# Second staging place, in the idle half of the output buffer, for the first batch's W block sums, with its own store semaphore

A Trainium2 kernel in raw Bass, reviewed for correctness before it was run.

## The reference

~~~python
import numpy as np
import jax
import jax.numpy as jnp
def _softmax(x, axis=-1):
    return jax.nn.softmax(x, axis=axis)
def _gelu(x):
    return jax.nn.gelu(x, approximate=True)
def _silu(x):
    return jax.nn.silu(x)
def _sigmoid(x):
    return jax.nn.sigmoid(x)
def _layernorm(x, axis=-1, eps=1e-05):
    m = jnp.mean(x, axis=axis, keepdims=True)
    v = jnp.var(x, axis=axis, keepdims=True)
    return (x - m) / jnp.sqrt(v + eps)
def _scatter_add(tgt, idx, src, axis=0):
    return tgt.at[idx].add(src)
def _segment_sum(src, seg, n):
    return jax.ops.segment_sum(src, seg, n)
kernel_name = 'mk_cond_resid_d2_seqx_r2_091e92'
def setup_inputs(seed: int=0):
    np.random.seed(seed)
    _w = jnp.asarray
    def _rec_inputs():
        import jax
        import jax.numpy as jnp
        _rk = jax.random.key(seed)
        x = -7.109e-05 + 0.9999 * jax.random.normal(jax.random.fold_in(_rk, 1), (8, 512, 2048), jnp.float32)
        _lenS = 512 - jax.random.randint(jax.random.fold_in(_rk, 7), (8,), 0, max(1, 512 // 4) + 1, jnp.int32)
        _lenS2 = 512 - jax.random.randint(jax.random.fold_in(_rk, 8), (8,), 0, max(1, 512 // 4) + 1, jnp.int32)
        itok_B_4_50 = jax.random.randint(jax.random.fold_in(_rk, 11), (8,), 4, 51, jnp.int32)
        itok_B_0_7 = jax.random.randint(jax.random.fold_in(_rk, 12), (8,), 0, 8, jnp.int32)
        return (x, itok_B_4_50, itok_B_0_7)
    x, itok_B_4_50, itok_B_0_7 = _rec_inputs()
    def _L0_cond_setup():
        import jax, jax.numpy as jnp
        import numpy as np
        RANK = 16
        ALPHA = 16.0
        SCALING = ALPHA / RANK
        key = jax.random.key(seed)
        k1, k2, k3, k4 = jax.random.split(key, 4)
        batch, n_tok, d_in, d_out, n_adapters, rank = (8, 1024, 2048, 2048, 64, RANK)
        x = jax.random.normal(k1, (batch, n_tok, d_in), dtype=jnp.float32)
        A = jax.random.normal(k2, (n_adapters, d_out, rank), dtype=jnp.float32) * 0.02
        B = jax.random.normal(k3, (n_adapters, rank, d_in), dtype=jnp.float32)
        adapter_ids = jax.random.randint(k4, (batch,), 0, n_adapters, dtype=jnp.int32)
        return {'x': x, 'A': A, 'B': B, 'adapter_ids': adapter_ids}
    _L0_cond_all = _L0_cond_setup()
    _L0_cond_in = {k: v for k, v in _L0_cond_all.items() if k in ('A', 'B')}
    del _L0_cond_all
    def _L1_cond_setup():
        import jax, jax.numpy as jnp
        import numpy as np
        TOP_K = 2
        LANG_BIAS = 5.0
        SCALING = 32.0 / 16.0
        LANGUAGE_PAD_ID = -1
        key = jax.random.key(seed)
        ks = jax.random.split(key, 6)
        B, T, D, O, E, R = (4, 1024, 2048, 2048, 8, 16)
        x = jax.random.normal(ks[0], (B, T, D), dtype=jnp.float32)
        language_ids = jax.random.randint(ks[1], (B,), 0, E).astype(jnp.int64)
        W = jax.random.normal(ks[2], (O, D), dtype=jnp.float32) * (1.0 / np.sqrt(D))
        Wr = jax.random.normal(ks[3], (E, D), dtype=jnp.float32) * (1.0 / np.sqrt(D))
        A = jax.random.normal(ks[4], (E, R, D), dtype=jnp.float32) * (1.0 / np.sqrt(D))
        Bm = jax.random.normal(ks[5], (O, R), dtype=jnp.float32) * 0.0
        Bm = jnp.broadcast_to(Bm, (E, O, R)) + jax.random.normal(ks[5], (E, O, R), dtype=jnp.float32) * 0.02
        return {'x': x, 'language_ids': language_ids, 'W': W, 'Wr': Wr, 'A': A, 'B': Bm}
    _L1_cond_all = _L1_cond_setup()
    _L1_cond_in = {k: v for k, v in _L1_cond_all.items() if k in ('W', 'Wr', 'A', 'B')}
    del _L1_cond_all
    return {'x': x, 'itok_B_4_50': itok_B_4_50, 'itok_B_0_7': itok_B_0_7, 'L0_cond_A': _L0_cond_in['A'], 'L0_cond_B': _L0_cond_in['B'], 'L1_cond_W': _L1_cond_in['W'], 'L1_cond_Wr': _L1_cond_in['Wr'], 'L1_cond_A': _L1_cond_in['A'], 'L1_cond_B': _L1_cond_in['B']}
def reference(x, itok_B_4_50, itok_B_0_7, L0_cond_A, L0_cond_B, L1_cond_W, L1_cond_Wr, L1_cond_A, L1_cond_B):
    import jax
    import jax.numpy as jnp
    def _L0_cond_ref(x, A, B, adapter_ids):
        import jax, jax.numpy as jnp
        import numpy as np
        RANK = 16
        ALPHA = 16.0
        SCALING = ALPHA / RANK
        B_req = B[adapter_ids]
        A_req = A[adapter_ids]
        Bx = jnp.einsum('bni,bri->bnr', x, B_req)
        out = jnp.einsum('bnr,bor->bno', Bx, A_req)
        return out * SCALING
    def _L1_cond_ref(x, language_ids, W, Wr, A, B):
        import jax, jax.numpy as jnp
        import numpy as np
        TOP_K = 2
        LANG_BIAS = 5.0
        SCALING = 32.0 / 16.0
        LANGUAGE_PAD_ID = -1
        base = jnp.einsum('btd,od->bto', x, W)
        E = Wr.shape[0]
        logits = jnp.einsum('btd,ed->bte', x.astype(jnp.float32), Wr.astype(jnp.float32))
        expert_targets = language_ids
        valid = expert_targets >= 0
        tgt = jnp.where(valid, expert_targets, 0)
        bias = jax.nn.one_hot(tgt, E, dtype=logits.dtype) * LANG_BIAS
        bias = jnp.where(valid[:, None], bias, 0.0)
        logits = logits + bias[:, None, :]
        topw, topi = jax.lax.top_k(logits, TOP_K)
        weights = jax.nn.softmax(topw, axis=-1)
        gates = jnp.sum(jax.nn.one_hot(topi, E, dtype=weights.dtype) * weights[..., None], axis=-2)
        gates = gates.astype(x.dtype)
        h = jnp.einsum('btd,erd->bter', x, A)
        lora_out = jnp.einsum('bter,bte,eor->bto', h, gates, B)
        return base + SCALING * lora_out
    x = x + _L0_cond_ref(x, L0_cond_A, L0_cond_B, itok_B_4_50)
    x = x + _L1_cond_ref(x, itok_B_0_7, L1_cond_W, L1_cond_Wr, L1_cond_A, L1_cond_B)
    return x
_drawn_inputs = setup_inputs
def setup_inputs(seed=0):
    import zlib
    import numpy as np
    out = dict(_drawn_inputs(seed))
    spreads = {}
    factors = {}
    for name, (base, spread) in spreads.items():
        noise = np.random.default_rng([zlib.crc32(name.encode()), seed]).standard_normal(out[name].shape)
        drawn = base * np.exp(spread * noise) if base else spread * noise
        out[name] = jnp.asarray(drawn.astype(out[name].dtype))
    for name, factor in factors.items():
        out[name] = (out[name] * factor).astype(out[name].dtype)
    return out
~~~

## The kernel before

This version passed the check below.

Parts that the change does not touch are left out, as marked.

~~~python
import concourse.bass as bass
from concourse import mybir
from contextlib import ExitStack
def adapted_moe_lora_kernel(nc, x, adapter_ids, language_ids, A0, B0, W, Wr, A, Bm, out):
    f32, f32r, i32, u32 = mybir.dt.float32, mybir.dt.float32r, mybir.dt.int32, mybir.dt.uint32
    ALU = mybir.AluOpType
    ACT = mybir.ActivationFunctionType
    P = 128
    NB, T, D = x.shape
    NAD, _, R = A0.shape
    E = Wr.shape[0]
    LANG_BIAS, SCALING = 5.0, 2.0
    KT = D // P
    TT = T // P
    ER = E * R
    NAUX = ER + E
    AW = NAUX + R
    ES = E + R
    LOW = 256
    CW = 512
    HT = T // 2
    HK = KT // 2
    HO = D // 2
    KP = HK // 2
    AG = D + NAUX
    assert NB * R == P and ER == P and KT == 16 and TT == 4 and D == 4 * CW
    NI = 7
    LORA = {1: (0, 0), 3: (1, 1), 4: (1, 2), 6: (0, 1)}
    PLAN = []
# ... lines 30 to 35 left out
    SLOT_OF = {unit: i for i, unit in enumerate(PLAN)}
    UNIT_AT = [SLOT_OF[product, 0, 0] for product in range(NI)]
    SLOTS0, SLOTS = 36, len(PLAN)
    RING, RAWS = 3, 4
    SR = 6
    t_scr = nc.dram_tensor("t_scr", (NI, 2, KP, P, 2, CW), f32, kind="Internal").ap()
    a_scr = nc.dram_tensor("a_scr", (2, P, AG), f32, kind="Internal").ap()
    b0_scr = nc.dram_tensor("b0_scr", (P, KT, 2, P), f32, kind="Internal").ap()
    bt_scr = nc.dram_tensor("bt_scr", (P, 3, HO), f32, kind="Internal").ap()
# ... lines 45 to 52 left out
    LAST = pair_of(NB, 0)
# ... lines 54 to 58 left out
    USED = [0]
# ... lines 60 to 63 left out
    BUFS = [(0, 1, 2, 3, None), (0, 1, 2, 3, 4), (5, 6, 0, 2, 3)]
# ... lines 65 to 68 left out
    with ctx:
        def sem(name):
            return ctx.enter_context(nc.semaphore(name))
        def sb(name, shape, dt, c=ctx):
            return c.enter_context(nc.sbuf_tensor(name, shape, dt))
# ... lines 74 to 79 left out
        xst = sb("xst", [P, 2, 2, CW], f32)
        ost = sb("ost", [P, 4, CW], f32)
        s1 = ExitStack()
        bt = sb("bt", [P, D], f32, s1)
# ... lines 84 to 96 left out
        ix = sb("ix", [P, TT, E], u32)
        ixf = sb("ixf", [P, TT, 2], f32)
        df = sb("df", [P, TT], f32)
        ex = sb("ex", [P, TT], f32)
        den = sb("den", [P, TT], f32)
        wt2 = sb("wt2", [P, TT, 2], f32)
        oh = sb("oh", [P, TT, 2, E], f32)
        ohw = sb("ohw", [P, TT, 2, E], f32)
        gate = sb("gate", [P, TT, E], f32)
        tst = sb("tst", [P, 4, HT], f32)
        hg = auxl[:, :, 0:ER]
        pb = ctx.enter_context(nc.psum_tensor("pb", [P, 8, CW], f32))
        ids = sb("ids", [1, NB], i32)
        lid = sb("lid", [P, NB], i32)
        lidf = sb("lidf", [P, NB], f32)
        ioi = sb("ioi", [P, E], i32)
        s2 = ExitStack()
        an = sb("an", [P, D], f32, s2)
        wrn = sb("wrn", [P, D], f32, s2)
        b0n = sb("b0n", [P, D], f32, s2)
        a0t = sb("a0t", [P, D], f32, s2)
        a0h = sb("a0h", [P, KT, P], f32r, s2)
        a0n = sb("a0n", [P, NB, KT, R], f32, s2)
        b0h = sb("b0h", [P, KT, P], f32, s2)
        xah0 = sb("xah0", [P, 2, 2, HT], f32r, s2)
        xal0 = sb("xal0", [P, 2, 2, HT], f32r, s2)
        a0l = sb("a0l", [P, KT, P], f32r, s2)
        a0p = sb("a0p", [P, KT, NB, R], f32, s2)
        b0l = sb("b0l", [P, KT, P], f32, s2)
        s2.close()
        wh = sb("wh", [P, RING, 2, CW], f32r)
        wl = sb("wl", [P, RING, 2, CW], f32r)
        s3 = ExitStack()
        xh0 = sb("xh0", [P, HK, 4, HT], f32r, s3)
        xl0 = sb("xl0", [P, HK, 4, HT], f32r, s3)
        s3.close()
        pool_b = sb("pool_b", [P, 3, HK, HT], f32)
        u3 = sb("u3", [P, 2, 2, CW], f32)
        sh = sb("sh", [P, SR, 2, HT], f32r)
        sl = sb("sl", [P, SR, 2, HT], f32r)
        u2 = sb("u2", [P, 2, 2, CW], f32)
        bn = ost[:, :, :].rearrange("p t n -> p (t n)").rearrange("p (e j r) -> p e j r", e=E, j=KT)
        bnj = xst[:, :, :, :].rearrange("p a t n -> p (a t n)").rearrange("p (j n) -> p j n", j=KT)
        arh = a0n[:, :, :, :].rearrange("p b j r -> p (b j r)")
        arl = a0p[:, :, :, :].rearrange("p j b r -> p (j b r)")
        gxl, gx = late[:, 0:NAUX], late[:, 256:256 + NAUX]
        gs = [late[:, 512 + 256 * s:512 + 256 * s + NAUX] for s in range(2)]
        def quarter(b, q):
            n = BUFS[b][q]
            return pool_a[:, n, :, :] if n < 4 else pool_b[:, n - 4, :, :]
        def two(b, q, kp):
            return quarter(b, q)[:, 2 * kp:2 * kp + 2, :].rearrange("p k t -> p (k t)")
        def four(b, q, half):
            return quarter(b, q)[:, 4 * half:4 * half + 4, :].rearrange("p k t -> p (k t)")
        c_pool, c_lang, c_ap, c_aph, c_apl, c_bp, c_bph, c_bpl = (
            sem(n) for n in ("c_pool", "c_lang", "c_ap", "c_aph", "c_apl", "c_bp", "c_bph", "c_bpl"))
        c_a0p, c_at, c_ac, c_ah, c_al, c_arh, c_ar = (
            sem(n) for n in ("c_a0p", "c_at", "c_ac", "c_ah", "c_al", "c_arh", "c_ar"))
        c_gm, c_gx, c_gh, c_bnj, c_bt, c_btc = (sem(n) for n in ("c_gm", "c_gx", "c_gh", "c_bnj", "c_bt", "c_btc"))
        d_ids, d_lid, d_wr, d_b0, d_a0, d_bn, d_w2 = (
            sem(n) for n in ("d_ids", "d_lid", "d_wr", "d_b0", "d_a0", "d_bn", "d_w2"))
        d_a = [sem(f"d_an{n}") for n in range(2)]
        d_b0s, d_as, d_gs, d_bt, d_btd, d_ar, d_ag, d_bc = (
            sem(n) for n in ("d_b0s", "d_as", "d_gs", "d_bt", "d_btd", "d_ar", "d_ag", "d_bc"))
        d_x0 = [sem(f"d_x0{n}") for n in range(4)]
        d_x = [sem(f"d_x{n}") for n in range(2)]
        d_raw = [sem(f"d_raw{n}") for n in range(RAWS)]
        d_ts, d_bs = sem("d_ts"), [sem(f"d_bs{n}") for n in range(2)]
        d_ost = [sem(f"d_ost{c}") for c in range(2)]
        d_u2 = [sem(f"d_u2{c}") for c in range(2)]
        d_u3 = [sem(f"d_u3{c}") for c in range(2)]
        c_x0 = [sem(f"c_x0{n}") for n in range(2)]
        c_tr, c_xc, c_xh, c_xl, c_ax = (sem(n) for n in ("c_tr", "c_xc", "c_xh", "c_xl", "c_ax"))
        c_dl, c_x1, c_h0, c_l0, c_add = (sem(n) for n in ("c_dl", "c_x1", "c_h0", "c_l0", "c_add"))
        c_sph, c_spl, c_wh, c_wl, c_used = (sem(n) for n in ("c_sph", "c_spl", "c_wh", "c_wl", "c_used"))
        c_wt, c_wc, c_id, c_t = (sem(n) for n in ("c_wt", "c_wc", "c_id", "c_t"))
        c_sum, c_eva, c_evd = (sem(n) for n in ("c_sum", "c_eva", "c_evd"))
        c_gp, c_ga, c_gd = (sem(n) for n in ("c_gp", "c_ga", "c_gd"))
        GP, GA, GD = 3, 7, 27
        def sum_of(b, product, c):
            return TT * TT + (b - 1) * 2 * NI + 2 * product + c + 1
        EVD_AT = {1: 1, 2: 3, 3: 5, 4: 7, 5: 9, 6: 13}
        def evd_of(b, product, c):
            return 8 + (b - 1) * 14 + EVD_AT[product] + (2 * c if product == 5 else c)
        def eva_of(b, product, c):
            return 8 + (b - 1) * 2 + c + 1
        def wait_evacuated(e, b, product, c):
            if b == 0:
                e.wait_ge(c_evd, 7 + c)
                e.wait_ge(c_eva, 7 + c)
            elif product == 0:
                e.wait_ge(c_eva, eva_of(b, product, c))
            else:
                e.wait_ge(c_evd, evd_of(b, product, c) + (product == 5))
        def wait_used(e, g):
            b, i = place(g)
            if not ends_sum(b, i):
                e.wait_ge(c_used, USED[g + 1])
            elif b == 0:
                e.wait_ge(c_sum, 4 * (i // 9) + 4)
            else:
                e.wait_ge(c_sum, sum_of(b, PLAN[i][0], PLAN[i][1]))
        x_v = x.rearrange("b (a t p) n -> b a p t n", a=2, p=P)
        def x_place(n, m):
            return xst[:, m % 2, :, :] if n or m % 4 < 2 else ost[:, 2 * (m % 2):2 * (m % 2) + 2, :]
        x_b = x.rearrange("b (h v j) (c k a i) -> b h c k a j v i", h=2, j=32, c=4, k=4, a=4)
        def x_block(m):
            return xst[:, m % 2, :, :].rearrange("p t n -> p (t n)").rearrange("p (v k i) -> p v k i", v=8, k=4)
        def x_turn(e, n, u):
            q, kp = x_unit(u)
            m = u // 2
            if u % 2 == 0:
                e.wait_ge(d_x[m % 2], 64 + 256 * (4 * (n - 2) + m // 2 + 1))
            if kp == 0:
                b = n - 1
                if q < 2:
                    if n == 2:
                        wait_used(e, SLOTS0 - 1)
                    else:
                        e.wait_ge(c_spl, split_of(b - 1, 6, 3) + 1)
                else:
                    e.wait_ge(c_spl, split_of(b, q, 3) + 1)
                    e.wait_ge(c_add, 8 * b)
            e.transpose(two(n, q, kp).rearrange("p (k v j) -> p v k j", k=2, v=8),
                        x_block(m)[:, :, u % 2 * 2:u % 2 * 2 + 2, :]).then_inc(c_xc, 1)
        def x_load(e, n, m, parts=range(4)):
            half, cols = m // 4, m % 4
            if n == 0:
                if m >= 4:
                    e.wait_ge(c_tr, 2 * m - 6)
            elif n == 1 and m < 2:
                e.wait_ge(c_bt, 4)
            elif n == 1 or (n == 2 and m < 2):
                if 0 in parts:
                    e.wait_ge(c_tr, 16 * n + 2 * m - 2)
# ... lines 232 to 298 left out
        def x_lo(e, n, u):
            q, kp = x_unit(u)
            e.wait_ge(c_xh, 16 * n + u + 1)
            e.tensor_tensor(out=x_low(n, u).rearrange("p k t -> p (k t)"), in0=two(n, q, kp),
                            in1=x_high(n, u).rearrange("p k t -> p (k t)").bitcast(f32), op=ALU.subtract)\
             .then_inc(c_xl, 1)
        def aux_bank(n, half):
# ... lines 306 to 332 left out
        def aux_sum(e, n, half):
            e.wait_ge(c_ga, GA * n + half + 1)
            bank = aux_bank(n, half)
            e.tensor_tensor(out=aux[:, 2 * half:2 * half + 2, :], in0=pb[:, bank:bank + 2, 0:AW],
                            in1=auxl[:, 2 * half:2 * half + 2, :], op=ALU.add).then_inc(c_gd, 1)
        def bx_hi(e, n):
            e.wait_ge(c_gd, GD * n + 2)
            e.copy(st48[:, :, 0:R].bitcast(f32r), aux[:, :, NAUX:AW]).then_inc(c_ga, 1)
            e.copy(st48[:, :, 2 * R:3 * R].bitcast(f32r), aux[:, :, NAUX:AW]).then_inc(c_ga, 1)
        def bx_lo(e, n):
            e.wait_ge(c_ga, GA * n + 4)
            e.tensor_tensor(out=st48[:, :, R:2 * R], in0=aux[:, :, NAUX:AW], in1=st48[:, :, 0:R], op=ALU.subtract)\
             .then_inc(c_gd, 1)
        def bx_transpose(e, n):
# ... lines 347 to 368 left out
        def aux_final(e, n):
            e.wait_ge(c_gp, GP * n + 2)
            for m in range(2):
                e.tensor_tensor(out=aux[:, 2 * m:2 * m + 2, 0:NAUX], in0=aux[:, 2 * m:2 * m + 2, 0:NAUX],
                                in1=pb[:, 4 + m, 0:2 * NAUX].rearrange("p (t n) -> p t n", t=2), op=ALU.add)\
                 .then_inc(c_gd, 1)
        def top_two(e, n):
            e.wait_ge(c_gd, GD * n + 5)
            e.tensor_tensor(out=lg[:, :, :], in0=aux[:, :, ER:NAUX],
                            in1=bias[:, n:n + 1, :].to_broadcast([P, TT, E]), op=ALU.add).then_inc(c_gd, 1)
            e.wait_ge(c_gd, GD * n + 6)
            for t in range(TT):
                e.max(mx[:, t, :], lg[:, t, :]).then_inc(c_gd, 1)
            e.wait_ge(c_gd, GD * n + 10)
            e.tensor_tensor(out=df[:, :], in0=mx[:, :, 1], in1=mx[:, :, 0], op=ALU.subtract).then_inc(c_gd, 1)
            for t in range(TT):
                e.max_index(ix[:, t, :], mx[:, t, :], lg[:, t, :]).then_inc(c_gd, 1)
# ... lines 386 to 388 left out
        def gate_weights(e, n):
            e.wait_ge(c_gd, GD * n + 15)
            e.tensor_copy(ixf[:, :, :], ix[:, :, 0:2]).then_inc(c_gd, 1)
            e.wait_ge(c_ga, GA * n + 6)
            e.tensor_scalar(den[:, :], ex[:, :], 1.0 / SCALING, 1.0 / SCALING, ALU.mult, ALU.add).then_inc(c_gd, 1)
            e.wait_ge(c_gd, GD * n + 16)
            e.tensor_tensor(out=oh[:, :, :, :], in0=iota[:, :].unsqueeze(1).unsqueeze(1).to_broadcast([P, TT, 2, E]),
# ... lines 396 to 404 left out
        def gated(e, n):
            e.wait_ge(c_gd, GD * n + 21)
            e.tensor_tensor(out=gate[:, :, :], in0=ohw[:, :, 0, :], in1=ohw[:, :, 1, :], op=ALU.add).then_inc(c_gd, 1)
            e.wait_ge(c_gd, GD * n + 22)
            for t in range(TT):
# ... lines 410 to 426 left out
        def hg_lo(e, n):
            e.wait_ge(c_ga, GA * n + 7)
            e.tensor_tensor(out=hgl[:, :], in0=pb[:, 6, :], in1=hgh[:, :].bitcast(f32), op=ALU.subtract)\
             .then_inc(c_gd, 1)
        def delta_unit(n, u):
# ... lines 432 to 458 left out
        def adapt(e, n, u):
            q, kp = delta_unit(n, u)
            e.wait_ge(c_dl, 16 * n + u + 1)
            e.tensor_tensor(out=two(n, q, kp), in0=two(n, q, kp), in1=pb[:, delta_bank(n, u), :], op=ALU.add)\
             .then_inc(c_x1, 1)
        def first_hi(e, u):
# ... lines 465 to 476 left out
        def first_lo(e, u):
            q, kp = delta_unit(0, u)
            e.wait_ge(c_h0, u + 1)
            e.tensor_tensor(out=xl0[:, 2 * kp:2 * kp + 2, q, :], in0=quarter(0, q)[:, 2 * kp:2 * kp + 2, :],
                            in1=xh0[:, 2 * kp:2 * kp + 2, q, :].bitcast(f32), op=ALU.subtract).then_inc(c_l0, 1)
        def add_s1(e, b, half):
            e.wait_ge(c_x1, 16 * b + 16)
            if b == 1:
                wait_used(e, SLOTS0 - 1)
            else:
                e.wait_ge(c_spl, split_of(b - 1, 4, 3) + 1)
            e.tensor_tensor(out=four(b, 4, half), in0=four(b, 2, half), in1=four(b, 3, half), op=ALU.add)\
             .then_inc(c_add, 1)
        def add_s3(e, b, half):
            e.wait_ge(c_add, 8 * (b - 1) + 2)
            e.tensor_tensor(out=four(b, 2, half), in0=four(b, 0, half), in1=four(b, 2, half), op=ALU.subtract)\
             .then_inc(c_add, 1)
        def add_s2(e, b, half):
            e.wait_ge(c_add, 8 * (b - 1) + 4)
            e.wait_ge(c_spl, split_of(b, 0, 3) + 1)
            e.tensor_tensor(out=four(b, 0, half), in0=four(b, 4, half), in1=four(b, 0, half), op=ALU.subtract)\
             .then_inc(c_add, 1)
        def add_s4(e, b, half):
            e.wait_ge(c_add, 8 * (b - 1) + 6)
            e.wait_ge(c_spl, split_of(b, 1, 3) + 1)
            e.tensor_tensor(out=four(b, 1, half), in0=four(b, 1, half), in1=four(b, 0, half), op=ALU.subtract)\
             .then_inc(c_add, 1)
        SUM_QUARTER = (0, 1, 0, 2, 3, 4, 1)
        SUM_READY = {2: 4, 3: 2, 5: 0, 6: 6}
# ... lines 506 to 519 left out
        def sum_lo(e, b, product, kp):
            h = split_of(b, product, kp)
            e.wait_ge(c_sph, h + 1)
            e.tensor_tensor(out=sl[:, h % SR, :, :].rearrange("p k t -> p (k t)"), in0=two(b, SUM_QUARTER[product], kp),
                            in1=sh[:, h % SR, :, :].rearrange("p k t -> p (k t)").bitcast(f32), op=ALU.subtract)\
             .then_inc(c_spl, 1)
        def w_number(g):
# ... lines 527 to 531 left out
        def raw_before(s):
            return raw_in(SLOTS0 - 2 + s) if s < 2 else 0
        def raw_landed(e, g):
            if g == 2:
                e.wait_ge(d_w2, 64)
            else:
                e.wait_ge(d_raw[raw_place(g)], raw_in(g))
        raw_w = W.rearrange("(w c j p) (h k n) -> c k w p j h n", w=2, c=4, j=2, p=P, h=2, k=HK)
        def w_raw(g):
            place = wrn[:, 0:2 * CW] if g == 2 else raw[:, raw_place(g), :, :].rearrange("p a n -> p (a n)")
            return place.rearrange("p (j h n) -> p j h n", j=4, h=2)
        def w_kept(g):
            return raw[:, 2 + w_number(g) % 2, :, :]
        def first_load(e, g):
            c, k = divmod(g, 9)
            if g == 2:
                e.wait_ge(c_ap, 3)
            elif g == 9:
                e.wait_ge(c_wt, 2 * w_number(6) + 2)
            elif g >= 3:
                before = {3: 0, 4: 1, 8: 7}.get(g, g - 2)
                if before % 9 == 8:
                    e.wait_ge(c_wl, before + 1)
                else:
                    e.wait_ge(c_wt, 2 * w_number(before) + 2)
            if g == 8:
                e.wait_ge(d_bt, 16)
            landed = d_w2 if g == 2 else d_raw[raw_place(g)]
            for w in range(2):
                if k == 8:
                    e.dma_start(raw[:, g % 2, 0, w * HT:(w + 1) * HT], bt_scr[:, w, c * HT:(c + 1) * HT])\
                     .then_inc(landed, 16)
                else:
                    for h in range(2):
                        e.dma_start(w_raw(g)[:, 2 * w:2 * w + 2, h, :], raw_w[c, k, w, :, :, h, :])\
                         .then_inc(landed, 16)
        def add_identity(e, g):
            c, k = divmod(g, 9)
            if k // 2 != c:
                return
            raw_landed(e, g)
            for h in range(2):
                block = w_raw(g)[:, 2 * h + k % 2, h, :]
                e.tensor_tensor(out=block, in0=block, in1=ident[:, :], op=ALU.add).then_inc(c_id, 1)
        def w_transpose(e, g, h):
            c, k = divmod(g, 9)
            w = w_number(g)
            if h == 0:
                raw_landed(e, g)
                if k // 2 == c:
                    e.wait_ge(c_id, 4 * c + 2 * (k % 2) + 2)
            if w or h:
                e.wait_ge(c_wc, 2 * w + h)
            else:
                wait_kept(e, 0, 15)
            for j in range(4):
                last = e.transpose(pb[:, 7, j * P:(j + 1) * P], w_raw(g)[:, j, h, :], ident[:, :])
            last.then_inc(c_wt, 1)
        def w_keep(e, g, h):
            w = w_number(g)
            if h == 0 and w >= 2:
                before = g - 2 - (g % 9 < 2)
                e.wait_ge(c_wl, before + 1)
                e.wait_ge(c_t, 4 * w - 4)
                e.wait_ge(d_bs[w % 2], 32 * (w // 2))
            e.wait_ge(c_wt, 2 * w + h + 1)
            e.copy(w_kept(g)[:, h, :], pb[:, 7, :]).then_inc(c_wc, 1)
        def w_sums(e, g):
            w = w_number(g)
            b11, b12 = w_kept(g)[:, 0, 0:HT], w_kept(g)[:, 0, HT:CW]
            b21, b22 = w_kept(g)[:, 1, 0:HT], w_kept(g)[:, 1, HT:CW]
            e.wait_ge(c_wc, 2 * w + 2)
            if w:
                e.wait_ge(d_ts, 16 * w)
            e.tensor_tensor(out=tst[:, 1, :], in0=b22, in1=b12, op=ALU.subtract).then_inc(c_t, 1)
            e.tensor_tensor(out=tst[:, 3, :], in0=b12, in1=b11, op=ALU.subtract).then_inc(c_t, 1)
            e.wait_ge(c_t, 4 * w + 1)
            e.tensor_tensor(out=tst[:, 0, :], in0=tst[:, 1, :], in1=b11, op=ALU.add).then_inc(c_t, 1)
            e.wait_ge(c_t, 4 * w + 3)
            e.tensor_tensor(out=tst[:, 2, :], in0=b21, in1=tst[:, 0, :], op=ALU.subtract).then_inc(c_t, 1)
        def w_place(g, first, n):
            c, k = divmod(g, 9)
            return t_scr[first:first + n, c // 2, k // 2, :, k % 2, c % 2 * HT:(c % 2 + 1) * HT].rearrange("i p n -> p i n")
        def w_store(e, g):
            w = w_number(g)
            e.wait_ge(c_wc, 2 * w + 2)
            e.dma_start(w_place(g, 0, 2), w_kept(g)[:, :, 0:HT]).then_inc(d_bs[w % 2], 16)
            e.dma_start(w_place(g, 6, 1), w_kept(g)[:, 1:2, HT:CW]).then_inc(d_bs[w % 2], 16)
        def w_sums_store(e, g):
            w = w_number(g)
            e.wait_ge(c_t, 4 * w + 4)
            e.dma_start(w_place(g, 2, 4), tst[:, :, :]).then_inc(d_ts, 16)
        def pair_load(e, g):
            b, i = place(g)
            s = (g - SLOTS0) % RAWS
            if g >= SLOTS0 + RAWS:
                e.wait_ge(c_wl, g - RAWS + 1)
                if g == SLOTS0 + RAWS:
                    e.wait_ge(d_ts, 16 * 32)
            elif s == 0:
                e.wait_ge(c_wt, 64)
                for m in range(2):
                    e.wait_ge(d_bs[m], 32 * 8)
            elif s == 1:
                e.wait_ge(c_wl, SLOTS0)
            else:
                e.wait_ge(c_wl, SLOTS0 - 4 + s)
                e.wait_ge(c_t, 4 * (28 + s + 1))
                e.wait_ge(d_bs[s - 2], 32 * 16)
            product, c, kp = PLAN[i]
            if c is None:
                if g == SLOTS0 + SLOT_OF[1, None, None]:
                    e.wait_ge(d_btd, 16)
                source = bt_scr[:, LORA[product][1], :].rearrange("p (c n) -> p c n", c=2)
            else:
                source = t_scr[product, c, kp]
            e.dma_start(raw[:, s, :, :], source).then_inc(d_raw[s], 16)
        def pair_source(g):
            b, i = place(g)
            if b:
                return raw[:, (g - SLOTS0) % RAWS, :, :].rearrange("p a n -> p (a n)")
            return raw[:, g % 2, 0, :] if i % 9 == 8 else w_kept(g).rearrange("p a n -> p (a n)")
        def pair_split(t, g):
            n = CW if g < SLOTS0 and g % 9 == 8 else 2 * CW
            return t[:, g % RING, :, :].rearrange("p a n -> p (a n)")[:, 0:n]
        def pair_hi(e, g):
            b, i = place(g)
            if b:
                s = (g - SLOTS0) % RAWS
                e.wait_ge(d_raw[s], raw_before(s) + 16 * ((g - SLOTS0) // RAWS + 1))
            elif i % 9 == 8:
                raw_landed(e, g)
            else:
                e.wait_ge(c_wc, 2 * w_number(g) + 2)
            if g >= RING:
                wait_used(e, g - RING)
            e.copy(pair_split(wh, g), pair_source(g)).then_inc(c_wh, 1)
        def pair_lo(e, g):
            e.wait_ge(c_wh, g + 1)
            e.tensor_tensor(out=pair_split(wl, g), in0=pair_source(g), in1=pair_split(wh, g).bitcast(f32),
                            op=ALU.subtract).then_inc(c_wl, 1)
        def three_products(e, o, h, l, g, k, start, stop):
            e.matmul(o, h, wh[:, g % RING, k, :], start=start, stop=False)
            e.matmul(o, h, wl[:, g % RING, k, :], start=False, stop=False)
            return e.matmul(o, l, wh[:, g % RING, k, :], start=False, stop=stop)
        def first_products(e, i, h):
            c, k = divmod(i, 9)
            if h == 0:
                e.wait_ge(c_wl, i + 1)
            if c == 0 and k % 2 == 0:
                e.wait_ge(c_l0, 2 * k + 2 + 2 * h)
            for t in range(TT):
                if c and k == 0 and h == 0:
                    e.wait_ge((c_evd, c_eva)[t % 2], 2 * c - 1 + t // 2)
                toks = slice(t % 2 * P, (t % 2 + 1) * P)
                q = t // 2 * 2 + h
                last = three_products(e, pb[:, t, :], xh0[:, k, q, toks], xl0[:, k, q, toks], i, h,
                                      k == 0 and h == 0, False)
            if h == 1:
                last.then_inc(c_used, 1)
        def first_gated(e, i):
            e.wait_ge(c_wl, i + 1)
            if i == 8:
                e.wait_ge(c_gd, GD)
            for t in range(TT):
                toks = slice(t * P, (t + 1) * P)
                three_products(e, pb[:, t, :], hgh[:, toks], hgl[:, toks], i, 0, False, True).then_inc(c_sum, 1)
        def first_evacuate(e, c, t):
            e.wait_ge(c_sum, 4 * c + t + 1)
            if c:
                e.wait_ge(d_ost[t // 2], 32 * c)
            if t % 2:
                e.copy(ost[:, t, :], pb[:, t, :]).then_inc(c_eva, 1)
            else:
                e.tensor_copy(ost[:, t, :], pb[:, t, :]).then_inc(c_evd, 1)
        def first_store(e, c, t):
            e.wait_ge((c_evd, c_eva)[t % 2], 2 * c + 1 + t // 2)
            e.dma_start(out[0, t * P:(t + 1) * P, :].rearrange("p (w c n) -> p w c n", w=2, c=4)[:, :, c, :],
                        ost[:, t, :].rearrange("p (w n) -> p w n", w=2)).then_inc(d_ost[t // 2], 16)
        def products(e, b, i):
            g = pair_of(b, i)
            product, c, kp = PLAN[i]
            h = split_of(b, product, kp)
            e.wait_ge(c_wl, g + 1)
            if c == 0:
                e.wait_ge(c_spl, h + 1)
            first = kp == 0 and (c == 0 or product not in LORA)
            if first and product:
                wait_evacuated(e, b, product - 1, c)
            elif first:
                wait_evacuated(e, b - 1, NI - 1, c)
            end = ends_sum(b, i)
            for k in range(2):
                for t in range(2):
                    toks = slice(t * P, (t + 1) * P)
                    last = three_products(e, pb[:, 2 * c + t, :], sh[:, h % SR, k, toks], sl[:, h % SR, k, toks], g, k,
                                          first and k == 0, end and k == 1)
            if end:
                last.then_inc(c_sum, 1)
            else:
                last.then_inc(c_used, 1)
        def gated_products(e, b, i):
            g = pair_of(b, i)
            product = PLAN[i][0]
            half = LORA[product][0]
            e.wait_ge(c_wl, g + 1)
            if product == 1:
                e.wait_ge(c_gd, GD * (b + 1))
            for c in range(2):
                if c:
                    wait_evacuated(e, b, product - 1, c)
                for t in range(2):
                    toks = slice((2 * half + t) * P, (2 * half + t + 1) * P)
                    last = three_products(e, pb[:, 2 * c + t, :], hgh[:, toks], hgl[:, toks], g, c,
                                          c == 1, c == 0)
                if c == 0:
                    last.then_inc(c_sum, 1)
            last.then_inc(c_used, 1)
        def acc(c):
            return pb[:, 2 * c:2 * c + 2, :]
        def keep_sum(e, b, c):
            e.wait_ge(c_sum, sum_of(b, 0, c))
            if b > 1:
                e.wait_ge(d_u2[c], 16 * (b - 1))
            e.copy(u2[:, c, :, :], acc(c)).then_inc(c_eva, 1)
        def add_sum(e, b, product, c):
            e.wait_ge(c_sum, sum_of(b, product, c))
            if product == 1:
                e.wait_ge(c_eva, eva_of(b, 0, c))
                e.wait_ge(d_ost[c], 128 + 32 * (b - 1))
                e.tensor_tensor(out=ost[:, 2 * c:2 * c + 2, :], in0=u2[:, c, :, :], in1=acc(c), op=ALU.add)\
                 .then_inc(c_evd, 1)
            elif product == 2:
                e.tensor_tensor(out=u2[:, c, :, :], in0=u2[:, c, :, :], in1=acc(c), op=ALU.add).then_inc(c_evd, 1)
            elif product == 3:
                e.wait_ge(c_evd, evd_of(b, 2, c))
                if b > 1:
                    e.wait_ge(d_u3[c], 16 * (b - 1))
                e.tensor_tensor(out=u3[:, c, :, :], in0=u2[:, c, :, :], in1=acc(c), op=ALU.add).then_inc(c_evd, 1)
            elif product == 4:
                e.wait_ge(c_evd, evd_of(b, 3, c))
                e.wait_ge(d_ost[c], 128 + 32 * (b - 1) + 16)
                e.tensor_tensor(out=ost[:, 2 * c:2 * c + 2, :], in0=u3[:, c, :, :], in1=acc(c), op=ALU.add)\
                 .then_inc(c_evd, 1)
            elif product == 5:
                e.wait_ge(c_evd, evd_of(b, 4, c))
                e.tensor_tensor(out=u2[:, c, :, :], in0=u2[:, c, :, :], in1=acc(c), op=ALU.add).then_inc(c_evd, 1)
                e.tensor_tensor(out=u3[:, c, :, :], in0=u3[:, c, :, :], in1=acc(c), op=ALU.add).then_inc(c_evd, 1)
            else:
                e.wait_ge(c_evd, evd_of(b, 5, c))
                e.tensor_tensor(out=u2[:, c, :, :], in0=u2[:, c, :, :], in1=acc(c), op=ALU.add).then_inc(c_evd, 1)
        out_v = out.rearrange("b (a t p) n -> b a p t n", a=2, p=P)
        def store(e, b, product, c):
            if product == 1:
                e.wait_ge(c_evd, evd_of(b, 1, c))
                e.dma_start(out_v[b, 0, :, :, c * CW:(c + 1) * CW], ost[:, 2 * c:2 * c + 2, :]).then_inc(d_ost[c], 16)
            elif product == 4:
                e.wait_ge(c_evd, evd_of(b, 4, c))
                e.dma_start(out_v[b, 1, :, :, c * CW:(c + 1) * CW], ost[:, 2 * c:2 * c + 2, :]).then_inc(d_ost[c], 16)
            elif product == 5:
                e.wait_ge(c_evd, evd_of(b, 5, c) + 1)
# ... lines 793 to 796 left out
        SUM_AT = {}
# ... lines 798 to 800 left out
        SPLIT_AT = {}
# ... lines 802 to 806 left out
        X_AT = {4 * (u // 2) + 4 + u % 2: u for u in range(16)}
        AUX_AT = {at + 3: u for at, u in X_AT.items()}
        LOAD_AT = {4 * m - 3 + a: (m, a) for m in range(2, 8) for a in range(4)}
# ... lines 810 to 822 left out
        G_ROWS = ((0, 0), (R, 0), (2 * R, 1))
# ... lines 824 to 838 left out
        A_AT = (1, 2, 4, 5)
# ... lines 840 to 842 left out
        def a_lo(e, m):
            e.wait_ge(c_aph, A_AT[m])
            e.tensor_tensor(out=awb[:, 4 * m:4 * m + 4, 1, 0:ER], in0=pb[:, m, :].rearrange("p (k n) -> p k n", k=4),
                            in1=awb[:, 4 * m:4 * m + 4, 0, 0:ER].bitcast(f32), op=ALU.subtract).then_inc(c_apl, 1)
        def small_hi(e):
            e.wait_ge(c_ap, 3)
            e.copy(awb[:, :, 0, ER:AW], pb[:, 5, 0:KT * ES].rearrange("p (k n) -> p k n", k=KT)).then_inc(c_aph, 1)
        def small_lo(e):
            e.wait_ge(c_aph, 3)
            e.tensor_tensor(out=awb[:, :, 1, ER:AW], in0=pb[:, 5, 0:KT * ES].rearrange("p (k n) -> p k n", k=KT),
                            in1=awb[:, :, 0, ER:AW].bitcast(f32), op=ALU.subtract).then_inc(c_apl, 1)
        def b0_transpose(e, m):
            if m == 0:
# ... lines 856 to 867 left out
        def b0_lo(e, m):
            e.wait_ge(c_bph, m + 1)
            e.tensor_tensor(out=b0l[:, 4 * m:4 * m + 4, :].rearrange("p k n -> p (k n)").bitcast(f32r),
                            in0=pb[:, 2 + m % 2, :], in1=b0h[:, 4 * m:4 * m + 4, :].rearrange("p k n -> p (k n)"),
                            op=ALU.subtract).then_inc(c_bpl, 1)
        def a0_order(e):
            e.wait_ge(d_a0, 16 * NB)
# ... lines 875 to 900 left out
        def a0_lo(e, g):
            e.wait_ge(c_ah, g + 1)
            e.tensor_tensor(out=a0l[:, 4 * g:4 * g + 4, :].rearrange("p k n -> p (k n)"), in0=pb[:, a0_bank(4 + g), :],
                            in1=a0h[:, 4 * g:4 * g + 4, :].rearrange("p k n -> p (k n)").bitcast(f32),
                            op=ALU.subtract).then_inc(c_al, 1)
        def a0_rows_hi(e, half):
            cols = slice(half * HO, (half + 1) * HO)
            e.wait_ge(c_ac, 4)
            e.copy(arh[:, cols].bitcast(f32r), a0t[:, cols]).then_inc(c_arh, 1)
        def a0_rows_lo(e, half):
            cols = slice(half * HO, (half + 1) * HO)
            e.wait_ge(c_arh, half + 1)
            e.tensor_tensor(out=arl[:, cols].bitcast(f32r), in0=a0t[:, cols], in1=arh[:, cols], op=ALU.subtract)\
             .then_inc(c_ar, 1)
        def g_products(e, tiles):
# ... lines 916 to 928 left out
        def g_sum(e):
            e.wait_ge(c_gx, 1)
            e.tensor_tensor(out=gx, in0=pb[:, 4, 0:NAUX], in1=gxl, op=ALU.add).then_inc(c_gx, 1)
        def g_hi(e):
            e.wait_ge(c_gx, 2)
            e.copy(gs[0].bitcast(f32r), gx).then_inc(c_gh, 1)
        def g_lo(e):
            e.wait_ge(c_gh, 1)
            e.tensor_tensor(out=gs[1].bitcast(f32r), in0=gx, in1=gs[0], op=ALU.subtract).then_inc(c_gh, 1)
        def bt_transpose(e, q):
            if q == 0:
                e.wait_ge(c_bnj, E)
                e.wait_ge(c_x1, 4)
            else:
# ... lines 943 to 950 left out
        def bt_difference(e):
            e.wait_ge(c_btc, 4)
            e.wait_ge(d_gs, 32)
            e.wait_ge(d_ag, 48)
            e.tensor_tensor(out=late[:, :], in0=bt[:, 0:HO], in1=bt[:, HO:D], op=ALU.subtract).then_inc(c_btc, 1)
        def bt_store(e):
            e.wait_ge(c_btc, 4)
# ... lines 958 to 1090 left out
        def pool_start(e):
# ... lines 1092 to 1102 left out
            for m in range(E):
                if m == 4:
                    w_store(e, 0)
                e.tensor_copy(bnj[:, :, m * R:(m + 1) * R], bn[:, m, :, :]).then_inc(c_bnj, 1)
            w_sums_store(e, 0)
            w_store(e, 1)
# ... lines 1109 to 1394 left out
        def sp_main(e):
# ... lines 1396 to 1437 left out
            for c in range(2):
                e.wait_ge(d_ost[c], 128 + 32 * (NB - 1))
                e.wait_ge(d_u2[c], 16 * (NB - 1))
                e.wait_ge(d_u3[c], 16 * (NB - 1))
# ... lines 1442 to 1462 left out
_INS = ["x", "itok_B_4_50", "itok_B_0_7", "L0_cond_A", "L0_cond_B", "L1_cond_W", "L1_cond_Wr", "L1_cond_A", "L1_cond_B"]
_OUTS = [((8, 512, 2048), "float32")]
def kernel(**inputs):
# ... lines 1466 to 1471 left out
    for name in _INS:
        a = _np.ascontiguousarray(inputs[name])
        arrays[f"in_{name}_dram"] = a
        args.append(nc.dram_tensor(f"in_{name}_dram", a.shape, _mybir.dt.from_np(a.dtype), kind="ExternalInput").ap())
    for i, (shape, dtype) in enumerate(_OUTS):
        dt = _mybir.dt.from_np(_np.dtype(dtype))
        args.append(nc.dram_tensor(f"out_{i}_dram", shape, dt, kind="ExternalOutput").ap())
# ... lines 1479 to 1482 left out
~~~

## The change

While batch 0 runs, each W block pair gives four sums that are staged in `tst` and stored to `t_scr`. With one staging place, every new set has to wait for the previous store to land. The change adds a second place in `ost[:, 0:2, :]`, used for chosen slots while that half of `ost` holds no output, and splits `d_ts` into one semaphore per place. `w_sums`, `first_evacuate` and the `pair_load` with g = `SLOTS0 + RAWS` now wait on counts from `sums_in`.

~~~diff
--- before.py
+++ after.py
@@ -160,9 +160,9 @@
             sem(n) for n in ("d_b0s", "d_as", "d_gs", "d_bt", "d_btd", "d_ar", "d_ag", "d_bc"))
         d_x0 = [sem(f"d_x0{n}") for n in range(4)]
         d_x = [sem(f"d_x{n}") for n in range(2)]
         d_raw = [sem(f"d_raw{n}") for n in range(RAWS)]
-        d_ts, d_bs = sem("d_ts"), [sem(f"d_bs{n}") for n in range(2)]
+        d_ts, d_bs = ([sem(f"{name}{n}") for n in range(2)] for name in ("d_ts", "d_bs"))
         d_ost = [sem(f"d_ost{c}") for c in range(2)]
         d_u2 = [sem(f"d_u2{c}") for c in range(2)]
         d_u3 = [sem(f"d_u3{c}") for c in range(2)]
         c_x0 = [sem(f"c_x0{n}") for n in range(2)]
@@ -595,21 +595,33 @@
                 e.wait_ge(c_t, 4 * w - 4)
                 e.wait_ge(d_bs[w % 2], 32 * (w // 2))
             e.wait_ge(c_wt, 2 * w + h + 1)
             e.copy(w_kept(g)[:, h, :], pb[:, 7, :]).then_inc(c_wc, 1)
+        def sum_place(g):
+            return (0, 0, 0, 1, 0, 1, 0, 1)[g] if g < 8 else (1, 0, 0, 1, 0, 1, 0, 1)[g % 9]
+        def sums_in(n, g):
+            return 16 * sum(1 for m in range(g) if m % 9 != 8 and sum_place(m) == n)
+        def w_sum(g):
+            return ost[:, 0:2, :].rearrange("p t (s n) -> p (t s) n", s=2) if sum_place(g) else tst[:, :, :]
         def w_sums(e, g):
             w = w_number(g)
+            t, n = w_sum(g), sum_place(g)
             b11, b12 = w_kept(g)[:, 0, 0:HT], w_kept(g)[:, 0, HT:CW]
             b21, b22 = w_kept(g)[:, 1, 0:HT], w_kept(g)[:, 1, HT:CW]
             e.wait_ge(c_wc, 2 * w + 2)
-            if w:
-                e.wait_ge(d_ts, 16 * w)
-            e.tensor_tensor(out=tst[:, 1, :], in0=b22, in1=b12, op=ALU.subtract).then_inc(c_t, 1)
-            e.tensor_tensor(out=tst[:, 3, :], in0=b12, in1=b11, op=ALU.subtract).then_inc(c_t, 1)
+            if sums_in(n, g):
+                e.wait_ge(d_ts[n], sums_in(n, g))
+            if g == 3:
+                e.wait_ge(c_bnj, E)
+            if n and g % 9 == 3 and g > 9:
+                for m in range(2):
+                    e.wait_ge(d_ost[m], 32 * (g // 9))
+            e.tensor_tensor(out=t[:, 1, :], in0=b22, in1=b12, op=ALU.subtract).then_inc(c_t, 1)
+            e.tensor_tensor(out=t[:, 3, :], in0=b12, in1=b11, op=ALU.subtract).then_inc(c_t, 1)
             e.wait_ge(c_t, 4 * w + 1)
-            e.tensor_tensor(out=tst[:, 0, :], in0=tst[:, 1, :], in1=b11, op=ALU.add).then_inc(c_t, 1)
+            e.tensor_tensor(out=t[:, 0, :], in0=t[:, 1, :], in1=b11, op=ALU.add).then_inc(c_t, 1)
             e.wait_ge(c_t, 4 * w + 3)
-            e.tensor_tensor(out=tst[:, 2, :], in0=b21, in1=tst[:, 0, :], op=ALU.subtract).then_inc(c_t, 1)
+            e.tensor_tensor(out=t[:, 2, :], in0=b21, in1=t[:, 0, :], op=ALU.subtract).then_inc(c_t, 1)
         def w_place(g, first, n):
             c, k = divmod(g, 9)
             return t_scr[first:first + n, c // 2, k // 2, :, k % 2, c % 2 * HT:(c % 2 + 1) * HT].rearrange("i p n -> p i n")
         def w_store(e, g):
@@ -619,16 +631,17 @@
             e.dma_start(w_place(g, 6, 1), w_kept(g)[:, 1:2, HT:CW]).then_inc(d_bs[w % 2], 16)
         def w_sums_store(e, g):
             w = w_number(g)
             e.wait_ge(c_t, 4 * w + 4)
-            e.dma_start(w_place(g, 2, 4), tst[:, :, :]).then_inc(d_ts, 16)
+            e.dma_start(w_place(g, 2, 4), w_sum(g)).then_inc(d_ts[sum_place(g)], 16)
         def pair_load(e, g):
             b, i = place(g)
             s = (g - SLOTS0) % RAWS
             if g >= SLOTS0 + RAWS:
                 e.wait_ge(c_wl, g - RAWS + 1)
                 if g == SLOTS0 + RAWS:
-                    e.wait_ge(d_ts, 16 * 32)
+                    for n in range(2):
+                        e.wait_ge(d_ts[n], sums_in(n, SLOTS0))
             elif s == 0:
                 e.wait_ge(c_wt, 64)
                 for m in range(2):
                     e.wait_ge(d_bs[m], 32 * 8)
@@ -699,8 +712,10 @@
         def first_evacuate(e, c, t):
             e.wait_ge(c_sum, 4 * c + t + 1)
             if c:
                 e.wait_ge(d_ost[t // 2], 32 * c)
+            if t < 2:
+                e.wait_ge(d_ts[1], sums_in(1, 9 * c + 10))
             if t % 2:
                 e.copy(ost[:, t, :], pb[:, t, :]).then_inc(c_eva, 1)
             else:
                 e.tensor_copy(ost[:, t, :], pb[:, t, :]).then_inc(c_evd, 1)
~~~

## The check

The check is the build for the chip, then a run in the instruction-level simulator with its race detector on. The run must end, and the outputs must be finite and agree with the reference within bounds. The ways it can end:

A. it passes
B. a data race: two accesses to the same memory (SBUF, PSUM or DRAM) that nothing orders, a PSUM bank conflict among them
C. a semaphore race: a wait that different increments can meet, or an increment or clear that is not ordered with a wait and can change what the wait sees
D. deadlock or hang: instructions wait on each other for ever, whether the build finds the cycle, the simulator stops, or the run times out
E. NaN or inf turns up in an output or on the way
F. wrong values: finite, but they differ from the reference by more than the check allows
G. a read of memory that was never written or still holds another tile's data, or an access out of bounds
H. the build refuses the kernel: no space, an operand or instruction that the hardware rules do not allow, or a check of the builder such as low-precision accumulation
I. the chip stops the program with an error

## The review, before the run

**Staging schedule.** `sum_place` gives place 1 to g = 3, 5, 7 in the first chunk. In chunks 1 to 3 it gives place 1 to k = 0, 3, 5, 7. Place 1 therefore gets 3 + 4 + 4 + 4 = 15 stores, and place 0 gets 5 + 4 + 4 + 4 = 17. That makes 32, matching the old `16 * 32`. Each store is one DMA adding 16, so `d_ts[1]` ends at 240 and `d_ts[0]` at 272.

**Waits against those totals.**
- In `w_sums`, `sums_in(n, g)` counts only earlier stores to the same place. For g = 5 it is 16, for g = 9 it is 48, and for g = 12 it is 64. All are reachable.
- In `pair_load`, `sums_in(n, SLOTS0)` gives 272 and 240, exactly the totals.
- In `first_evacuate`, `e.wait_ge(d_ts[1], sums_in(1, 9 * c + 10))` is meant to include slot 9c + 9, the k = 0 slot of the next chunk. That slot is staged in `ost` before chunk c is evacuated.
  - c = 0 covers g = 3, 5, 7, 9, which is 64.
  - c = 1 covers g up to 18, which is 128.
  - c = 2 covers g up to 27, which is 192.
  - c = 3 evaluates `sums_in(1, 37)`, whose range includes m = 36.

Slot 36 is `SLOTS0`, the first slot of batch 1, and has no W block to sum. The filter does not exclude it: 36 % 9 = 0, so `m % 9 != 8` holds and `sum_place(36)` takes entry 0 of the second tuple, which is 1. The wait is therefore 16 * 16 = 256, and `d_ts[1]` stops at 240.

**Is chunk 3 evacuated through this function?** Yes. `wait_evacuated` for b = 0 needs `c_evd` and `c_eva` at 7 + c. Each chunk gives two of each, so 7 and 8 come only from c = 3. The later `d_ost[c]` wait of 128 also needs four chunks of two stores. With t = 0 on `tensor_copy` and t = 1 on `copy`, both engines stop at this wait. `c_evd` and `c_eva` then stay at 6, `products` for batch 1 never passes its wait for 7, and the kernel cannot finish. No other line shown increments `d_ts[1]`.

**Could a race appear first?**
- `ost` as `bn`: the Pool copies read it, and g = 3 waits `c_bnj >= E`, all eight copies. Safe.
- g = 9c + 9 against the evacuation of chunk c, for c = 0 to 2: sums, then `c_t`, then the store, then `d_ts[1]`, then the evacuation. Ordered.
- Evacuation and output store against the next place-1 sums: g = 12, 21, 30 wait both `d_ost` semaphores at 32, 64, 96, which are the finished stores of chunks 0, 1, 2. Later place-1 slots follow these.
- Tiles t = 2, 3 use `ost[:, 2:4, :]`, which the new place does not touch.
- Shared semaphore: the next store to a place needs sums that waited for the previous store. One DMA per semaphore is therefore in flight, and the partial increments the Trainium skill's DMA page warns of cannot be mixed.

**Shapes and build.** `ost[:, 0:2, :]` split by s = 2 is [128, 4, 256] f32, the shape of `tst` and of `w_place(g, 2, 4)`. The merge is contiguous. `sum_place(8)` would run past its tuple, but `sums_in` short-circuits it and W slots never have k = 8. The two-list generator unpacks correctly, and one more semaphore is no concern. No arithmetic changes.

**Less certain.** The issue order of `w_sums` relative to the evacuations is in omitted lines. If it were wrong, the result would also be a stall. The least trustworthy place is the bound `9 * c + 10` at the last chunk, where no next W chunk exists. It needed to be capped at `SLOTS0`.

Chances: A 2%, B 3%, C 1%, D 92%, E 0%, F 1%, G 0%, H 1%, I 0%.

Forecast: D.

## The result

The version deadlocked.

~~~text
DeadlockException: Deadlock detected!
simulate(): machine quiescent with 7 timeline(s) still parked — deadlock:
  core 0 I-10541: parked on SemWait { wait: SyncWait { sync_type: semaphore, id: 181, ant_name: Some("c_evd"), wait_mode: sem_ge_imm, wait_value: Some(7), wait_reg: None }, receive_overhead_ns: 12 }
  core 0 I-17593: parked on SemWait { wait: SyncWait { sync_type: semaphore, id: 96, ant_name: Some("barrier_Pool_Activation_PE_DVE_SP_gather"), wait_mode: sem_ge_imm, wait_value: Some(4), wait_reg: None }, receive_overhead_ns: 8 }
  core 0 I-3073: parked on SemWait { wait: SyncWait { sync_type: semaphore, id: 149, ant_name: Some("d_ts1"), wait_mode: sem_ge_imm, wait_value: Some(256), wait_reg: None }, receive_overhead_ns: 8 }
  core 0 I-3075: parked on DeviceAcquire { device: Engine { engine: Activation, component: WAIT_STAGE }, role: OTHER, parts: DeviceParts { mask: 65535, mode: 0 } }
  core 0 I-6032: parked on SemWait { wait: SyncWait { sync_type: semaphore, id: 149, ant_name: Some("d_ts1"), wait_mode: sem_ge_imm, wait_value: Some(256), wait_reg: None }, receive_overhead_ns: 7 }
  core 0 I-6034: parked on DeviceAcquire { device: Engine { engine: DVE, component: WAIT_STAGE }, role: OTHER, parts: DeviceParts { mask: 65535, mode: 0 } }
  core 0 I-672: parked on SemWait { wait: SyncWait { sync_type: semaphore, id: 181, ant_name: Some("c_evd"), wait_mode: sem_ge_imm, wait_value: Some(7), wait_reg: None }, receive_overhead_ns: 0 }
  Core 0: DVE is stuck at I-6032 (TensorCopy, kernel.py:721): d_ts1 (Sem149) is 240 and must be >= 256. Everything found on this core that adds to it has run; PL I-235 (DMACopy, kernel.py:635) is the last in program order.
  Core 0: ACT is stuck at I-3073 (TensorCopy, kernel.py:719): d_ts1 (Sem149) is 240 and must be >= 256. Everything found on this core that adds to it has run; PL I-235 (DMACopy, kernel.py:635) is the last in program order.
  Core 0: PE is stuck at I-10541 (EventSemaphore, just before kernel.py:687): c_evd (Sem181) is 6 and must be >= 7. DVE I-6032 (TensorCopy, kernel.py:721) would add 1, but DVE is stuck at it; 99 more instructions would add to it.
  Core 0: PL is stuck at I-17593 (EventSemaphore, just after kernel.py:635): barrier_Pool_Activation_PE_DVE_SP_gather (Sem96) is 0 and must be >= 4. SP I-17590 (Drain) would add 1, but comes 1244 instructions after I-672, where SP is stuck; 3 more instructions would add to it.
[cut]
~~~

## The repair

A later version passed the same check. Against the failing version:

~~~diff
--- before.py
+++ after.py
@@ -607,20 +607,19 @@
             t, n = w_sum(g), sum_place(g)
             b11, b12 = w_kept(g)[:, 0, 0:HT], w_kept(g)[:, 0, HT:CW]
             b21, b22 = w_kept(g)[:, 1, 0:HT], w_kept(g)[:, 1, HT:CW]
             e.wait_ge(c_wc, 2 * w + 2)
             if sums_in(n, g):
                 e.wait_ge(d_ts[n], sums_in(n, g))
             if g == 3:
                 e.wait_ge(c_bnj, E)
             if n and g % 9 == 3 and g > 9:
-                for m in range(2):
-                    e.wait_ge(d_ost[m], 32 * (g // 9))
+                e.wait_ge(d_ost[0], 32 * (g // 9))
             e.tensor_tensor(out=t[:, 1, :], in0=b22, in1=b12, op=ALU.subtract).then_inc(c_t, 1)
             e.tensor_tensor(out=t[:, 3, :], in0=b12, in1=b11, op=ALU.subtract).then_inc(c_t, 1)
             e.wait_ge(c_t, 4 * w + 1)
             e.tensor_tensor(out=t[:, 0, :], in0=t[:, 1, :], in1=b11, op=ALU.add).then_inc(c_t, 1)
             e.wait_ge(c_t, 4 * w + 3)
             e.tensor_tensor(out=t[:, 2, :], in0=b21, in1=t[:, 0, :], op=ALU.subtract).then_inc(c_t, 1)
         def w_place(g, first, n):
             c, k = divmod(g, 9)
             return t_scr[first:first + n, c // 2, k // 2, :, k % 2, c % 2 * HT:(c % 2 + 1) * HT].rearrange("i p n -> p i n")
@@ -708,19 +707,19 @@
                 e.wait_ge(c_gd, GD)
             for t in range(TT):
                 toks = slice(t * P, (t + 1) * P)
                 three_products(e, pb[:, t, :], hgh[:, toks], hgl[:, toks], i, 0, False, True).then_inc(c_sum, 1)
         def first_evacuate(e, c, t):
             e.wait_ge(c_sum, 4 * c + t + 1)
             if c:
                 e.wait_ge(d_ost[t // 2], 32 * c)
             if t < 2:
-                e.wait_ge(d_ts[1], sums_in(1, 9 * c + 10))
+                e.wait_ge(d_ts[1], sums_in(1, min(9 * c + 10, SLOTS0)))
             if t % 2:
                 e.copy(ost[:, t, :], pb[:, t, :]).then_inc(c_eva, 1)
             else:
                 e.tensor_copy(ost[:, t, :], pb[:, t, :]).then_inc(c_evd, 1)
         def first_store(e, c, t):
             e.wait_ge((c_evd, c_eva)[t % 2], 2 * c + 1 + t // 2)
             e.dma_start(out[0, t * P:(t + 1) * P, :].rearrange("p (w c n) -> p w c n", w=2, c=4)[:, :, c, :],
                         ost[:, t, :].rearrange("p (w n) -> p w n", w=2)).then_inc(d_ost[t // 2], 16)
         def products(e, b, i):
~~~

## Which parts matter

Each of these was run through the same check:

- only the part of the repair at lines 616 to 617 (from `for m in range(2):`) of the failing version: deadlocked, as before
- only the part of the repair at lines 717 to 717 (from `e.wait_ge(d_ts[1], sums_in(1, 9 * c + 10))`) of the failing version: passed the check

## Why

**The fault.** The new wait in `first_evacuate` asks for more stores than exist:

`e.wait_ge(d_ts[1], sums_in(1, 9 * c + 10))`

`sums_in(n, g)` adds 16 for each m below g with `m % 9 != 8 and sum_place(m) == n`. The bound `9 * c + 10` takes in slot 9c + 9, the first slot of the next chunk, whose sums are staged in `ost[:, 0:2, :]` before chunk c is evacuated. For c = 0, 1, 2 the wait is 64, 128 and 192, and all of these slots exist.

For c = 3 the range runs to m = 36. That is `SLOTS0`, the first slot of batch 1, which has no W block sums. The filter lets it through: 36 % 9 is 0, and `sum_place(36)` is entry 0 of the second tuple, which is 1. The wait becomes 16 × 16 = 256. The real stores to place 1 number 3 + 4 + 4 + 4 = 15, so the semaphore ends at 240. The tool prints both numbers: `d_ts1 (Sem149) is 240 and must be >= 256`. It adds that everything that adds to it has run, ending with the Pool queue's store at kernel.py:635, in `w_sums_store`.

**Code order and who waits for whom.**
1. All the stores to place 1 are issued, the last of them by the Pool queue, and they finish. The Pool queue then waits at a barrier.
2. DVE reaches the evacuation with c = 3, t = 0. Only c = 3 gives 256, and the `tensor_copy` branch with t < 2 is t = 0. ACT reaches c = 3, t = 1 by the `copy` branch. Each waits on `d_ts[1]` before its copy, so neither copy runs.
3. `c_evd` is at 6, two from each of three chunks. The seventh increment is the stalled `tensor_copy`'s own.
4. SP waits for `c_evd` at 7, which is what `first_store` asks for c = 3, t = 0. PE waits for 7 just before a matmul of `three_products`. `first_products` asks for at most 6, while `wait_evacuated` for b = 0, c = 0 asks for 7, so this fits the start of batch 1. The tool names the DVE instruction as the one that would add the missing count.
5. The Pool barrier needs four increments. One would come from an SP drain far behind SP's stall.

The waits are not in a cycle. The wait on `d_ts[1]`, at which DVE and ACT both stop, has no source for its last 16, and PE, SP and Pool queue behind it.

**The repair.** The line that cures it is `min(9 * c + 10, SLOTS0)`. For c = 3 the wait becomes `sums_in(1, 36)` = 240, the full count of real stores. That part alone passed the check.

It does not merely silence the check. The evacuation overwrites `ost[:, 0:2, :]`, so it must follow the last store that reads that half, g = 34. A wait of 240 demands exactly that. The waits for the earlier chunks do not change. `pair_load` in the failing version already used `sums_in(n, SLOTS0)` as the total.

The other part, at lines 616 to 617, has nothing to do with the fault. Alone, it deadlocked as before. It drops the wait on `d_ost[1]` before g = 12, 21 and 30. Place 1 covers tiles 0 and 1 only, whose output stores count on `d_ost[0]`, so the dropped wait protected nothing in place 1.

**Not settled.** The runs do not show whether dropping that wait saves time. The calls that put these helpers on the engines are in omitted lines, so the match of the SP and PE waits to their helpers rests on the value 7 and, for PE, the source line.

## On a chip

It would hang on a chip as well: only fifteen stores add 16 to `d_ts[1]`, so a wait for 256 is never met. This rests on the code and on the Trainium skill's "Debugging Trainium Hangs" page, which names unsatisfiable semaphore waits as a cause of kernel hangs.

## The review in hindsight

The review was right in letter and cause. The deciding step was to put every value of c into the new bound instead of trusting the formula: "c = 3 evaluates `sums_in(1, 37)`, whose range includes m = 36." It then checked whether the filter would drop slot 36, found that `sum_place(36)` is 1, and set 256 against the 240 it had counted from the two tuples. The tool printed the same two numbers.

It also showed that chunk 3 really passes through `first_evacuate`, because `wait_evacuated` asks for 7 and 8. It named the engines that run `tensor_copy` and `copy` as stalled, with the counters left at 6, and the tool shows DVE and ACT stuck there and `c_evd` at 6. It did not follow the stall to SP, which the tool lists too. The cap at `SLOTS0` that it asked for is the part of the repair that passed alone.

It listed the wait on both `d_ost` semaphores as safe, which it was, without noting that the one for tiles 2 and 3 guards nothing in place 1. That had no bearing on the result.

## What to carry to other kernels

When a wait's value comes from a counting helper, evaluate it on the first and last trip and compare it with the total number of increments the program issues. A bound that looks ahead to the next chunk needs a cap on the last trip, because a filter by remainder can count slots that belong to the next phase. When a deadlock report shows a semaphore stopped one increment short with every adder already run, look for a wait that counts one event too many, or for an event that is never issued.
